# A change to a kernel

A Trainium2 kernel in raw Bass. Each change is traced through the code before it is run; then its result is given, and at the end why.

## The inputs

From the reference program:

~~~python
kernel_name = 'mk_gnn_preln_d2_gnn_r64_dba9a5'
~~~

The reference program's inputs, by name, type and shape:

~~~text
x: float32 [100000, 16]
src: int32 [50000]
dst: int32 [50000]
edge_attr_16: float32 [50000, 16]
edge_attr_8: float32 [50000, 8]
L0_gnn_W1: float32 [8, 64]
L0_gnn_b1: float32 [64]
L0_gnn_W2: float32 [64, 256]
L0_gnn_b2: float32 [256]
L0_gnn_root: float32 [16, 16]
L0_gnn_bias: float32 [16]
L0_gnn_ln_w: float32 [16]
L0_gnn_ln_b: float32 [16]
L1_gnn_W_msg: float32 [16, 256]
L1_gnn_b_msg: float32 [256]
L1_gnn_W_attn: float32 [16, 256]
L1_gnn_b_attn: float32 [256]
~~~

## The kernel

This version passes the check below. Parts that the changes do not touch are left out, as marked.

~~~python
from contextlib import ExitStack
import concourse.bass as bass
from concourse import mybir
F32 = mybir.dt.float32
I32 = mybir.dt.int32
BF16 = mybir.dt.bfloat16
ALU = mybir.AluOpType
ACT = mybir.ActivationFunctionType
X = mybir.AxisListType.X
N = 100000
E = 50000
C = 16
P = 125
T = E // P
CT = 8
CE = CT * P
NCH = T // CT
NP = N // P
NS = NP // NCH
W = C * C
HID = 64
K8 = 8
ENDS = 2 * T
EP = 100
EG = ENDS // EP
SPLITC = E // 8 // (NCH // 2)
NB = 10
NN = NP // NB
EPS = 1e-5
SKIP = float(1 << 20)
BIG = 3.0e38
LINKS1 = 52
STEPS = NCH * 4
class Chain:
    def __init__(self, sem):
        self.sem, self.count, self.loop = sem, 0, None
    def next(self):
        self.count += 1
        if self.loop is None:
            return self.count
        i, first, per = self.loop
        return i * per + (self.count - first * per)
    def enter(self, i, first, per):
        self.loop = (i, first, per)
        self.start = self.count
    def leave(self, times):
        per = self.loop[2]
        assert self.count - self.start == per, (self.count, self.start, per)
        self.count = self.start + times * per
        self.loop = None
def gnn_kernel(nc, x, src_cols, dst, dst_cols, ends, end_cols, ea16T, ea8T, W1, b1, W2, b2, root, bias, ln_w, ln_b,
               Wm, bm, Wa, ba, ident, fold, out, part=2):
    agg_tab = nc.dram_tensor("agg_tab", [N, C + 1], F32, kind="Internal").ap()
    ft_tab = nc.dram_tensor("ft_tab", [N, C], F32, kind="Internal").ap()
    x1_tab = nc.dram_tensor("x1_tab", [N, C], F32, kind="Internal").ap()
    stack_tab = nc.dram_tensor("stack_tab", [6 * C, E], BF16, kind="Internal").ap()
    flag_tab = nc.dram_tensor("flag_tab", [E], F32, kind="Internal").ap()
    row_tab = nc.dram_tensor("row_tab", [4, T, 2, W], F32, kind="Internal").ap()
    with ExitStack() as ctx:
        def sb(name, shape, dt=F32):
            return ctx.enter_context(nc.sbuf_tensor(name, shape, dt))
        def sem(name):
            return ctx.enter_context(nc.semaphore(name))
        def sem2(name):
            return [sem(f"{name}_even"), sem(f"{name}_odd")]
        hb = sb("hb", [P, NP * C])
        ident_sb = sb("ident_sb", [128, 128])
        fold_sb = sb("fold_sb", [128, C])
        w1_sb = sb("w1_sb", [K8, HID])
        b1_sb = sb("b1_sb", [HID, 1])
        w2_sb = sb("w2_sb", [HID + 1, W])
        root_sb = sb("root_sb", [128, 128])
        bias_row = sb("bias_row", [1, 128])
        ones_row = sb("ones_row", [1, P])
        lnw_sb = sb("lnw_sb", [P, C])
        lnb_sb = sb("lnb_sb", [P, C])
        wf_sb = sb("wf_sb", [C + 1, 2 * W])
        wres = sb("wres", [C + 1, 2 * W])
        wpart = sb("wpart", [C + 1, 3, 2 * W], BF16)
        wstack = sb("wstack", [6 * C + 3, 2 * W], BF16)
# ... lines 81 to 86 left out
        ARENA = 27400
        arena = sb("arena", [128, ARENA])
        place = [0]
        def carve(rows, cols, dt=F32):
            words = cols if dt != BF16 else cols // 2
            a = arena[0:rows, place[0]:place[0] + words]
            place[0] += words
            assert place[0] <= ARENA, place[0]
            return a if dt == F32 else a.bitcast(dt)
        rr = carve(P, NP * C)
        base = place[0]
        xin = [carve(P, (CT + NS) * C).rearrange("p (t c) -> p t c", c=C) for _ in range(2)]
        hx = carve(P, (CT + NS) * C).rearrange("p (t c) -> p t c", c=C)
        sq = carve(P, (CT + NS) * C).rearrange("p (t c) -> p t c", c=C)
        st = carve(P, 4 * (CT + NS)).rearrange("p (k t) -> p k t", k=4)
        src0 = [carve(P, CT, I32) for _ in range(2)]
        ea8 = [carve(K8, CE) for _ in range(2)]
        dstb = [carve(P, CE, I32) for _ in range(2)]
        hid = [carve(HID + 1, CE) for _ in range(2)]
# ... lines 106 to 113 left out
        spr = carve(128, SPLITC)
        spb = carve(128, 3 * SPLITC, BF16).rearrange("p (k n) -> p k n", k=3)
        end_seg = carve(EP, EG * (C + 1)).rearrange("p (g c) -> p g c", g=EG)
        top0 = place[0]
        place[0] = 0
        d_i = carve(P, T, I32)
        d_next = carve(P, T, I32)
# ... lines 121 to 157 left out
        MT = [carve(P, 2 * W).rearrange("p (t w) -> p t w", t=2) for _ in range(2)]
# ... lines 159 to 179 left out
        bank = [ctx.enter_context(nc.psum_tensor(f"bank{i}", [128, 512], F32)) for i in range(8)]
        s_const = sem("s_const")
        s_dload = sem("s_dload")
        s_zero = sem("s_zero")
        s_zeroed = sem("s_zeroed")
# ... lines 185 to 187 left out
        s_root0 = sem("s_root0")
        s_ones = sem("s_ones")
        s_pad = sem("s_pad")
        s_wsplit = sem("s_wsplit")
        s_wstack = sem("s_wstack")
        s_dve = sem("s_dve")
        s_act = sem("s_act")
        s_cols = sem("s_cols")
        l0_in = sem2("l0_in")
        l0_got = sem2("l0_got")
        l0_z = sem("l0_z")
        l0_h = sem("l0_h")
        l0_w = sem("l0_w")
        l0_prod = sem("l0_prod")
        l0_hx = sem("l0_hx")
        l0_ht = sem("l0_ht")
        l0_htc = sem("l0_htc")
        l0_root = sem("l0_root")
        l0_rootc = sem("l0_rootc")
        l0_msg = sem("l0_msg")
        l0_seg = sem("l0_seg")
        l0_segc = sem("l0_segc")
# ... lines 210 to 269 left out
        def wait_pos(eng, s, value):
            if not (isinstance(value, int) and value <= 0):
                eng.wait_ge(s, value)
        def valid(i, k):
            return not isinstance(i, int) or 0 <= 8 * i + k < STEPS
        def run_slots(eng, slot, chain=None, links=0):
            turns = STEPS // 8
            for k in range(16):
# ... lines 278 to 289 left out
        def both(a):
            return a.rearrange("p (t w) -> p t w", t=2)
        block = ctx.enter_context(nc.Block())
        def bcast_rows(ap, rows, cols):
            return ap.rearrange("(a n) -> a n", a=1).broadcast_to([rows, cols])
        x_part = x.rearrange("(p n) c -> p (n c)", p=P)
        @block.sync
        def _(sp):
            def load(i, b):
                c = 2 * i + b
                if not (isinstance(i, int) and i == 0):
                    sp.wait_ge(l0_msg, c - 1)
                    sp.wait_ge(l0_seg, c - 1)
                sp.dma_start(src0[b], src_cols[:, bass.ds(c * CT, CT)]).then_inc(l0_in[b], 16)
                sp.dma_start(ea8[b], ea8T[:, bass.ds(c * CE, CE)]).then_inc(l0_in[b], 16)
                sp.dma_start(dstb[b], bcast_rows(dst[bass.ds(c * CE, CE)], P, CE)).then_inc(l0_in[b], 16)
                sp.dma_start(xin[b][:, CT:, :].rearrange("p t c -> p (t c)"),
                             x_part[:, bass.ds(c * NS * C, NS * C)]).then_inc(l0_in[b], 16)
                if b == 1:
                    if not (isinstance(i, int) and i == 0):
                        sp.wait_ge(sp_done, i)
                    sp.dma_start(spx, ea16T.rearrange("c (b n) -> (c b) n", b=8)[:, bass.ds(i * SPLITC, SPLITC)]
                                 ).then_inc(sp_in, 16)
# ... lines 313 to 318 left out
            ):
                sp.dma_start(dst_ap, src_ap).then_inc(s_dload, 16)
            sp.wait_ge(s_pad, 1)
            sp.dma_start(d_next[0:P - 1, :], dst_cols[1:P, :]).then_inc(s_dload, 16)
            for dst_ap, src_ap in (
                (ident_sb[:, :], ident), (fold_sb[:, :], fold), (w1_sb[:, :], W1),
                (b1_sb[:, :], b1.rearrange("(h a) -> h a", a=1)), (w2_sb[0:HID, :], W2),
                (w2_sb[HID:HID + 1, :], b2.rearrange("(a n) -> a n", a=1)),
                (lnw_sb[:, :], bcast_rows(ln_w, P, C)), (lnb_sb[:, :], bcast_rows(ln_b, P, C)),
                (wf_sb[0:C, 0:W], Wm), (wf_sb[0:C, W:2 * W], Wa),
                (wf_sb[C:C + 1, 0:W], bm.rearrange("(a n) -> a n", a=1)),
                (wf_sb[C:C + 1, W:2 * W], ba.rearrange("(a n) -> a n", a=1)),
            ):
                sp.dma_start(dst_ap, src_ap).then_inc(s_const, 16)
            sp.wait_ge(s_root0, 1)
            for n in range(8):
                sp.dma_start(root_sb[n * C:(n + 1) * C, n * C:(n + 1) * C], root).then_inc(s_const, 16)
                sp.dma_start(bias_row[0:1, n * C:(n + 1) * C], bias.rearrange("(a n) -> a n", a=1)).then_inc(s_const, 16)
            load(0, 1)
            with sp.Fori(1, NCH // 2) as i:
                load(i, 0)
                load(i, 1)
            sp.wait_ge(l0_put[0], 128 * (NCH // 2))
            sp.wait_ge(l0_put[1], 128 * (NCH // 2))
            sp.wait_ge(l0_end, 16 * EG)
            sp.wait_ge(l0_rootc, NCH)
            sp.wait_ge(sp_out, 96 * (NCH // 2))
            for k in range(NB):
                if k >= 2:
# ... lines 348 to 357 left out
            def load1(i, k):
                c, b = 2 * i + k // 4, (k % 8) // 4
                wait_pos(sp, l1_A, 8 * (c - 1))
                sp.sem_inc(l1_sp, 1)
                wait_pos(sp, l1_M, 4 * (c - 1))
                sp.sem_inc(l1_sp, 1)
                sp.dma_start(stk[b][0:6 * C, :], stack_tab[:, bass.ds(c * CE, CE)]).then_inc(l1_in[b], 16)
                sp.dma_start(flg[b], bcast_rows(flag_tab[bass.ds(c * CE, CE)], 128, CE)).then_inc(l1_in[b], 16)
                sp.dma_start(dsb[b], bcast_rows(dst[bass.ds(c * CE, CE)], P, CE)).then_inc(l1_in[b], 16)
            def load_idx(i, k):
                c, b = 2 * i + k // 4, (k % 8) // 4
                wait_pos(sp, l1_pre, c - 1)
                sp.sem_inc(l1_sp, 1)
                sp.dma_start(src1[b], src_cols[:, bass.ds(c * CT, CT)]).then_inc(l1_idx[b], 16)
            def rows_of(m, i, k):
                return row_tab[m, bass.ds(16 * i + 2 * k, 2), :, :].rearrange("t q w -> q t w")
# ... lines 374 to 403 left out
            for m in range(4):
                sp.dma_start(rows4[m], row_tab[m, :, :, :].rearrange("t q w -> (t q) w")
                             .rearrange("(g p) w -> p g w", p=EP)).then_inc(b_in, 16)
            sp.wait_ge(l1_put[0], 128 * (NCH // 2))
            sp.wait_ge(l1_put[1], 128 * (NCH // 2))
            sp.wait_ge(b_put, 16 * EG)
            for k in range(NB + 2):
# ... lines 411 to 423 left out
        def _(pool):
            pool.memset(root_sb[:, :], 0.0).then_inc(s_root0, 1)
            pool.memset(zero, 0.0).then_inc(s_zero, 1)
            def gather(i, b):
                pool.wait_ge(l0_in[b], 64 * (i + 1))
                pool.sem_inc(l0_gate, 1)
                for t in range(CT):
                    pool.indirect_dma_start(out=xin[b][:, t, :], out_offset=None, in_=x,
                                            in_offset=bass.IndirectOffsetOnAxis(ap=src0[b][:, t:t + 1], axis=0)
                                            ).then_inc(l0_got[b], 16)
            def scatter(i, b):
                pool.wait_ge(l0_segc, 2 * i + b + 1)
                pool.wait_ge(l0_sc, 2 * i + b + 1)
                pool.sem_inc(l0_gate, 1)
                for t in range(CT):
                    pool.indirect_dma_start(out=agg_tab, out_offset=bass.IndirectOffsetOnAxis(ap=sc0[b][:, t:t + 1], axis=0),
                                            in_=segs[b][:, t, :], in_offset=None,
                                            bounds_check=N - 1, oob_is_err=False).then_inc(l0_put[b], 16)
            gather(0, 0)
            gather(0, 1)
            pool.wait_ge(s_zeroed, 128)
            with pool.Fori(1, NCH // 2) as i:
                gather(i, 0)
                scatter(i - 1, 0)
# ... lines 448 to 450 left out
            scatter(NCH // 2 - 1, 1)
            pool.wait_ge(l0_runc, 1)
            for g in range(EG):
                pool.indirect_dma_start(out=agg_tab, out_offset=bass.IndirectOffsetOnAxis(ap=idx_e[:, g:g + 1], axis=0),
                                        in_=end_seg[:, g, :], in_offset=None,
                                        bounds_check=N - 1, oob_is_err=False).then_inc(l0_end, 16)
            for k in range(NB):
                pool.wait_ge(n_silu, k + 1)
                pool.wait_ge(n_in[k % 2], 32 * (k // 2 + 1))
                pool.tensor_tensor(hb[:, k * NN * C:(k + 1) * NN * C], ns[0].rearrange("p n c -> p (n c)"),
                                   xn[k % 2].rearrange("p n c -> p (n c)"), ALU.add).then_inc(n_x1, 1)
            if part == 1:
                return
            pool.wait_ge(s_zeroed_ft, 128)
            pool.wait_ge(n_out, 16 * NB)
            def gather1(i, d):
                b = d % 2
                pool.wait_ge(l1_idx[b], 16 * (i + d // 2 + 1))
                wait_pos(pool, l1_pre, 2 * i + d - 1)
                pool.sem_inc(l1_gate, 1)
                for t in range(CT):
                    pool.indirect_dma_start(out=rows1[b][:, t, :], out_offset=None, in_=x1_tab,
                                            in_offset=bass.IndirectOffsetOnAxis(ap=src1[b][:, t:t + 1], axis=0)
                                            ).then_inc(l1_got[b], 16)
            def scatter1(i, d):
                b = d % 2
                pool.wait_ge(l1_Fc, 2 * i + d + 1)
                pool.wait_ge(l1_sc, 2 * i + d + 1)
                pool.sem_inc(l1_gate, 1)
                for t in range(CT):
                    pool.indirect_dma_start(out=ft_tab, out_offset=bass.IndirectOffsetOnAxis(ap=sc1[b][:, t:t + 1], axis=0),
                                            in_=fts[b][:, t, :], in_offset=None,
                                            bounds_check=N - 1, oob_is_err=False).then_inc(l1_put[b], 16)
            for c in range(3):
                gather1(0, c)
# ... lines 486 to 491 left out
            for c in range(NCH - 4, NCH):
                scatter1(0, c)
            pool.wait_ge(b_fc, 1)
            for g in range(EG):
                pool.indirect_dma_start(out=ft_tab, out_offset=bass.IndirectOffsetOnAxis(ap=idx_e[:, g:g + 1], axis=0),
                                        in_=end_ft[:, g, :], in_offset=None,
                                        bounds_check=N - 1, oob_is_err=False).then_inc(b_put, 16)
        @block.tensor
        def _(pe):
            pe.wait_ge(s_const, 16 * 28)
            pe.wait_ge(s_ones, 1)
            def weights(i, b, s):
                c = 2 * i + b
                if not (isinstance(i, int) and i == 0 and b == 0 and s < 2):
                    pe.wait_ge(l0_prod, 4 * c + s - 1)
                for k in range(2):
                    t = 2 * s + k
                    ins = pe.matmul(bank[s % 2][0:P, k * W:(k + 1) * W], hid[b][:, t * P:(t + 1) * P], w2_sb[:, :],
                                    start=True, stop=True)
                ins.then_inc(l0_w, 1)
            def chunk(i, b):
                c = 2 * i + b
                pe.wait_ge(l0_in[b], 64 * (i + 1))
                if not (isinstance(i, int) and i == 0 and b == 0):
                    pe.wait_ge(l0_h, c)
                for k in range(2):
                    ins = pe.matmul(bank[2 + k][0:HID, 0:CE // 2], w1_sb[:, :], ea8[b][:, k * CE // 2:(k + 1) * CE // 2],
                                    start=True, stop=True)
                ins.then_inc(l0_z, 1)
                pe.wait_ge(l0_h, c + 1)
                weights(i, b, 0)
                weights(i, b, 1)
                pe.wait_ge(l0_hx, c + 1)
                if not (isinstance(i, int) and i == 0 and b == 0):
                    pe.wait_ge(l0_htc, c)
                for g in range(2):
                    ins = pe.transpose(bank[4][:, g * 128:g * 128 + P],
                                       hx[:, CT + 8 * g:CT + 8 * g + 8, :].rearrange("p t c -> p (t c)"),
                                       ident_sb[0:P, 0:P])
                ins.then_inc(l0_ht, 1)
                weights(i, b, 2)
                weights(i, b, 3)
                pe.wait_ge(l0_htc, c + 1)
                if not (isinstance(i, int) and i == 0 and b == 0):
                    pe.wait_ge(l0_rootc, c)
                for g in range(2):
                    pe.matmul(bank[5][0:P, g * 128:(g + 1) * 128], hT[:, g, :], root_sb[:, :], start=True, stop=False)
                    ins = pe.matmul(bank[5][0:P, g * 128:(g + 1) * 128], ones_row[:, :], bias_row[:, :],
                                    start=False, stop=True)
                ins.then_inc(l0_root, 1)
                pe.wait_ge(l0_msg, c + 1)
                if not (isinstance(i, int) and i == 0 and b == 0):
                    pe.wait_ge(l0_segc, c)
                for t in range(CT):
                    pe.matmul(bank[6][0:P, t * (C + 1):(t + 1) * (C + 1)], S0[b][:, t, :], msg[b][:, t, :],
                              start=True, stop=True)
                    ins = pe.matmul(bank[7][0:C + 1, 2 * t:2 * t + 2], msg[b][:, t, :], S0[b][:, t, 0:P:P - 1],
                                    start=True, stop=True)
                ins.then_inc(l0_seg, 1)
            chunk(0, 0)
            chunk(0, 1)
            with pe.Fori(1, NCH // 2) as i:
                chunk(i, 0)
                chunk(i, 1)
            pe.wait_ge(l0_run, 1)
            for g in range(EG):
                ins = pe.transpose(bank[6][0:EP, g * (C + 1):(g + 1) * (C + 1)], bound0[:, g * EP:(g + 1) * EP],
                                   ident_sb[0:C + 1, 0:C + 1])
            ins.then_inc(l0_runT, 1)
            if part == 1:
                return
            pe.wait_ge(s_wstack, 16 * 9)
            pe.wait_ge(l1_ones, 1)
            pe.wait_ge(l0_runc, 1)
            def edge_weights(i, k):
                b, s = (k % 8) // 4, k % 4
                n = 8 * i + k
                if s == 0:
                    if isinstance(i, int):
                        pe.wait_ge(l1_in[b], 48 * (n // 8 + 1))
                    else:
                        pe.wait_ge(l1_in[b], 48 * (i + k // 8 + 1))
                for t in range(2):
                    wait_pos(pe, l1_e, 2 * n + t - 1)
                    pe.matmul(bank[t][0:P, :], stk[b][:, (2 * s + t) * P:(2 * s + t + 1) * P], wstack[:, :],
                              start=True, stop=True).then_inc(l1_A, 1)
            def slot(i, k):
                if valid(i, k):
# ... lines 580 to 630 left out
            pe.wait_ge(b_row, 2)
            pe.wait_ge(l1_Fc, NCH)
            for j in range(12):
                m, h, r = j // 4, j // 2 % 2, j % 2
# ... lines 635 to 647 left out
        def _(act):
            def clear(tab, w, zeroed):
                eighth = NP * w // 8
                for k in range(8):
                    act.dma_start(tab.rearrange("(p n) c -> p (n c)", p=P)[:, k * eighth:(k + 1) * eighth],
                                  zero[:, 0:eighth]).then_inc(zeroed, 16)
            act.wait_ge(s_zero, 1)
            act.wait_ge(s_dload, 16 * 8)
            clear(agg_tab, C + 1, s_zeroed)
            act.wait_ge(s_flag, 1)
            act.dma_start(flag_tab.rearrange("(p n) -> p n", p=100), dq).then_inc(s_flagst, 16)
            act.wait_ge(s_wsplit, 1)
            for j, k in enumerate((0, 1, 0, 1, 2, 0)):
                act.dma_start(wstack[j * C:(j + 1) * C, :], wpart[0:C, k, :]).then_inc(s_wstack, 16)
            for k in range(3):
                act.dma_start(wstack[6 * C + k:6 * C + k + 1, :], wpart[C:C + 1, k, :]).then_inc(s_wstack, 16)
            act.wait_ge(s_const, 16 * 28)
            act.wait_ge(s_cols, 1)
            act.wait_ge(s_flagst, 16)
            def chunk(i, b):
                c = 2 * i + b
                act.wait_ge(l0_z, c + 1)
                if not (isinstance(i, int) and i == 0):
                    act.wait_ge(l0_w, 4 * (c - 1))
                z = [bank[2 + k][0:HID, 0:CE // 2] for k in range(2)]
                for k in range(2):
                    ins = nc.scalar.activation(hid[b][0:HID, k * CE // 2:(k + 1) * CE // 2], z[k], ACT.Silu,
                                               bias=b1_sb[:, 0:1])
                ins.then_inc(l0_h, 1)
                act.wait_ge(l0_ht, c + 1)
                if not (isinstance(i, int) and i == 0 and b == 0):
                    act.wait_ge(l0_root, c)
                nc.scalar.activation(hT, bank[4][:, 0:256].rearrange("p (g e) -> p g e", g=2)[:, :, 0:P],
                                     ACT.Copy).then_inc(l0_htc, 1)
                act.wait_ge(l0_root, c + 1)
                nc.scalar.activation(rr[:, bass.ds(c * NS * C, NS * C)], bank[5][0:P, 0:NS * C],
                                     ACT.Copy).then_inc(l0_rootc, 1)
                act.wait_ge(l0_seg, c + 1)
                if not (isinstance(i, int) and i == 0):
                    act.wait_ge(l0_put[b], 128 * i)
                nc.scalar.activation(bound0[:, bass.ds(c * 2 * CT, 2 * CT)], bank[7][0:C + 1, 0:2 * CT], ACT.Copy)
                nc.scalar.activation(segs[b].rearrange("p t c -> p (t c)"), bank[6][0:P, 0:CT * (C + 1)],
                                     ACT.Copy).then_inc(l0_segc, 1)
                if b == 1:
                    act.wait_ge(sp_done, i + 1)
                    for j, k in enumerate((0, 0, 1, 1, 0, 2)):
                        act.dma_start(stack_tab[j * C:(j + 1) * C, :].rearrange("c (b n) -> (c b) n", b=8)
                                      [:, bass.ds(i * SPLITC, SPLITC)], spb[:, k, :]).then_inc(sp_out, 16)
            chunk(0, 0)
            chunk(0, 1)
            clear(ft_tab, C, s_zeroed_ft)
            with act.Fori(1, NCH // 2) as i:
                chunk(i, 0)
                chunk(i, 1)
            act.wait_ge(l0_runT, 1)
            nc.scalar.activation(end_seg.rearrange("p g c -> p (g c)"), bank[6][0:EP, 0:EG * (C + 1)],
                                 ACT.Copy).then_inc(l0_runc, 1)
            for k in range(NB):
# ... lines 706 to 708 left out
                if k:
                    act.wait_ge(n_x1, k)
                nc.scalar.activation(ns[0], nz[k % 2], ACT.Silu).then_inc(n_silu, 1)
                if k:
                    act.dma_start(x1_tab.rearrange("(p n) c -> p (n c)", p=P)[:, (k - 1) * NN * C:k * NN * C],
# ... lines 714 to 777 left out
        def _(dve):
            ch = Chain(s_dve)
            V = nc.vector
            def link(ins):
                ins.then_inc(s_dve, 1)
                dve.wait_ge(s_dve, ch.next())
            def rstd(y, v, t, total):
                link(V.tensor_scalar(v, total, 1.0 / C, EPS, ALU.mult, ALU.add))
                link(V.tensor_scalar(y.bitcast(I32), v.bitcast(I32), -0.5, 1597463007.0, ALU.mult, ALU.add))
                for _ in range(3):
                    link(V.scalar_tensor_tensor(t, y, -0.5, v, ALU.mult, ALU.mult))
                    link(V.tensor_tensor(t, t, y, ALU.mult))
                    link(V.scalar_tensor_tensor(y, t, 1.5, y, ALU.add, ALU.mult))
            def wide(a, rows):
                return a.rearrange("p (n a) -> p n a", a=1).broadcast_to([P, rows, C])
            V.memset(d_next, -1).then_inc(s_pad, 1)
# ... lines 794 to 796 left out
            V.memset(ones_row[:, :], 1.0).then_inc(s_ones, 1)
            dve.wait_ge(s_dload, 16 * 8)
            link(V.tensor_copy(c1, d_i))
            link(V.tensor_copy(col_f[:, :, 0, :], c1.rearrange("p (c t) -> p c t", t=CT)))
# ... lines 801 to 821 left out
                                 ALU.is_equal))
            link(V.tensor_scalar(dq, dq, 2.0, -1.0, ALU.mult, ALU.add))
            V.tensor_scalar(dq, dq, BIG, None, ALU.mult).then_inc(s_flag, 1)
            dve.wait_ge(s_const, 16 * 28)
            link(V.tensor_copy(wpart[:, 0, :], wf_sb[:, :]))
            link(V.tensor_tensor(wres[:, :], wf_sb[:, :], wpart[:, 0, :], ALU.subtract))
            link(V.tensor_copy(wpart[:, 1, :], wres[:, :]))
            link(V.tensor_tensor(wres[:, :], wres[:, :], wpart[:, 1, :], ALU.subtract))
            V.tensor_copy(wpart[:, 2, :], wres[:, :]).then_inc(s_wsplit, 1)
            V.memset(sc0[0], 0).then_inc(s_cols, 1)
            R = CT + NS
            def layernorm(xi, b_c):
                tot, v, y, t = (st[:, k, :] for k in range(4))
                link(V.tensor_reduce(tot, xi, X, ALU.add))
                link(V.tensor_scalar(tot, tot, -1.0 / C, None, ALU.mult))
                link(V.tensor_tensor(xi, xi, wide(tot, R), ALU.add))
                link(V.tensor_tensor(sq, xi, xi, ALU.mult))
                link(V.tensor_reduce(tot, sq, X, ALU.add))
                rstd(y, v, t, tot)
                link(V.tensor_tensor(sq, xi, wide(y, R), ALU.mult))
            def chunk(i, b):
                c = 2 * i + b
                dve.wait_ge(l0_got[b], 128 * (i + 1))
                dve.wait_ge(l0_in[b], 64 * (i + 1))
                layernorm(xin[b], c)
                if not (isinstance(i, int) and i == 0 and b == 0):
                    dve.wait_ge(l0_ht, c)
                ins = V.tensor_scalar(hx, sq, 0.0, None, ALU.max)
                ins.then_inc(l0_hx, 1)
                dve.wait_ge(l0_hx, c + 1)
                V.tensor_tensor(hb[:, bass.ds(c * NS * C, NS * C)].rearrange("p (n c) -> p n c", c=C), hx[:, CT:, :],
                                lnb_sb[:, :].rearrange("p (a c) -> p a c", a=1).broadcast_to([P, NS, C]), ALU.add)
                link(V.tensor_copy(dc0, col_f[:, bass.ds(c, 1), 0, :].rearrange("p a t -> p (a t)")))
                if not (isinstance(i, int) and i == 0):
                    dve.wait_ge(l0_seg, c - 1)
                V.tensor_tensor(S0[b], dstb[b].rearrange("p (t e) -> p t e", e=P),
                                dc0.rearrange("p (t a) -> p t a", a=1).broadcast_to([P, CT, P]), ALU.is_equal)
                for s in range(4):
                    dve.wait_ge(l0_w, 4 * c + s + 1)
                    V.tensor_tensor(prod[s % 2].rearrange("p (r o) -> p r o", o=C),
                                    bank[s % 2][0:P, :].rearrange("p (r o) -> p r o", o=C),
                                    hx[:, 2 * s:2 * s + 2, :].rearrange("p t (c a) -> p (t c) a", a=1)
                                    .broadcast_to([P, 2 * C, C]), ALU.mult).then_inc(l0_prod, 1)
                    dve.wait_ge(l0_prod, 4 * c + s + 1)
                    ins = V.tensor_reduce(msg[b][:, 2 * s:2 * s + 2, 0:C],
                                          prod[s % 2].rearrange("p (t i o) -> p t o i", t=2, i=C), X, ALU.add)
                ins.then_inc(l0_msg, 1)
                if not (isinstance(i, int) and i == 0):
                    dve.wait_ge(l0_put[b], 128 * i)
                V.tensor_copy(sc0[b], col_i[:, bass.ds(c, 1), :].rearrange("p a t -> p (a t)")).then_inc(l0_sc, 1)
                if b == 1:
                    dve.wait_ge(sp_in, 16 * (i + 1))
                    if not (isinstance(i, int) and i == 0):
                        dve.wait_ge(sp_out, 96 * i)
                    link(V.tensor_copy(spb[:, 0, :], spx))
                    link(V.tensor_tensor(spr, spx, spb[:, 0, :], ALU.subtract))
                    link(V.tensor_copy(spb[:, 1, :], spr))
                    link(V.tensor_tensor(spr, spr, spb[:, 1, :], ALU.subtract))
                    V.tensor_copy(spb[:, 2, :], spr).then_inc(sp_done, 1)
            before = ch.count
            chunk(0, 0)
            chunk(0, 1)
            per = ch.count - before
            with dve.Fori(1, NCH // 2) as i:
                ch.enter(i, 1, per)
                chunk(i, 0)
                chunk(i, 1)
            ch.leave(NCH // 2 - 1)
            dve.wait_ge(l0_segc, NCH)
            link(V.tensor_tensor(bound0[:, :], bound0[:, :], live_e[0:C + 1, :], ALU.mult))
            V.tensor_tensor_scan(bound0[:, :], same_e[0:C + 1, :], bound0[:, :], 0.0, ALU.mult, ALU.add
                                 ).then_inc(l0_run, 1)
            for k in range(NB):
# ... lines 895 to 903 left out
                link(V.tensor_scalar(tot, tot, -1.0 / C, None, ALU.mult))
                V.tensor_tensor(nt, nt, wide(tot, NN), ALU.add).then_inc(n_sq, 1)
                dve.wait_ge(n_sqd, k + 1)
                link(V.tensor_reduce(tot, nq, X, ALU.add))
# ... lines 908 to 913 left out
                V.tensor_tensor(z, nt, hb[:, k * NN * C:(k + 1) * NN * C].rearrange("p (n c) -> p n c", c=C),
                                ALU.add).then_inc(n_z, 1)
                dve.wait_ge(n_z, k + 1)
            if part == 1:
# ... lines 918 to 922 left out
            def prelude(i, b):
# ... lines 924 to 934 left out
                wait_pos(dve, l1_L, c - 1)
                V.tensor_scalar(h1[b], sq1, 0.0, None, ALU.max).then_inc(l1_pre, 1)
                link(V.tensor_copy(dc1[b], col_f[:, bass.ds(c, 1), :, :].rearrange("p a k t -> p (a k) t")))
            def same_segment(i, b):
                c = 2 * i + b
                wait_pos(dve, l1_F, 4 * (c - 1))
                V.tensor_tensor(Sm[b], dsb[b].rearrange("p (t e) -> p t e", e=P),
                                dc1[b][:, 0, :].rearrange("p (t a) -> p t a", a=1).broadcast_to([P, CT, P]),
                                ALU.is_equal).then_inc(l1_S, 1)
            def slot(i, k):
                if valid(i, k) and k % 4 == 0:
                    prelude(i, k // 4)
                if valid(i, k):
                    n, b, s = 8 * i + k, k // 4, k % 4
                    wait_pos(dve, l1_rowd[k % 2], 16 * (n - 6 - k % 2))
                    for t in range(2):
                        dve.wait_ge(l1_A, 2 * n + t + 1)
                        V.tensor_tensor(En[k % 8][:, t, :, :].rearrange("p m (i o) -> p m i o", o=C),
                                        bank[t][0:P, :].rearrange("p (m i o) -> p m i o", m=2, o=C),
                                        h1[b][:, 2 * s + t, :].rearrange("p (m i o) -> p m i o", m=1, o=1)
                                        .broadcast_to([P, 2, C, C]), ALU.mult).then_inc(l1_e, 1)
                if valid(i, k) and k % 4 == 1:
                    same_segment(i, k // 4)
                if k % 4 == 1 and valid(i, k - 9):
                    c, b = 2 * i + (k - 9) // 4, ((k - 9) % 8) // 4
                    wait_pos(dve, l1_put[b], 128 * (i + (k - 9) // 8))
                    V.tensor_copy(sc1[b], col_i[:, bass.ds(c, 1), :].rearrange("p a t -> p (a t)")).then_inc(l1_sc, 1)
                if valid(i, k - 1):
                    n, b, s, q = 8 * i + k - 1, ((k - 1) % 8) // 4, (k - 1) % 4, (k - 1) % 2
# ... lines 964 to 969 left out
                if valid(i, k - 4):
# ... lines 971 to 974 left out
                    link(V.tensor_tensor(wv[q], at, En[(k - 4) % 8][:, :, 0, :], ALU.mult))
                    V.tensor_reduce(vr[q], wv[q].rearrange("p t (i o) -> p t o i", i=C), X, ALU.add).then_inc(l1_w, 1)
                if valid(i, k - 2):
                    n, q = 8 * i + k - 2, k % 2
# ... lines 979 to 981 left out
                    V.tensor_tensor(dd[q], En[(k - 2) % 8][:, :, 1, :], both(bank[4][0:P, :]),
                                    ALU.subtract).then_inc(l1_d, 1)
            run_slots(dve, slot, ch, LINKS1)
            dve.wait_ge(b_in, 64)
            V.tensor_tensor(rows4[0], rows4[0], rows4[1], ALU.subtract).then_inc(b_row, 1)
            dve.wait_ge(b_Tc, 12)
            dve.wait_ge(l1_Fc, NCH)
            V.tensor_scalar(bm_nf, live_e[:, :], 2.0, -1.0, ALU.mult, ALU.add)
            link(V.tensor_scalar(bm_sf, same_e[:, :], 2.0, -1.0, ALU.mult, ALU.add))
# ... lines 991 to 1010 left out
            for k in range(NB):
                dve.wait_ge(f_in[k % 3], 16 * (k // 3 + 1))
                V.tensor_tensor(fin[k % 3], fin[k % 3], hb[:, k * NN * C:(k + 1) * NN * C], ALU.add).then_inc(f_sum, 1)
_OUTS = [((N, C), 'float32')]
PART = 2
def kernel(**inputs):
# ... lines 1017 to 1024 left out
    sent = {
# ... lines 1026 to 1033 left out
        "fold": _np.tile(_np.eye(C, dtype=_np.float32), (8, 1)),
    }
    arrays, args = {}, []
    for name, value in sent.items():
        value = _np.ascontiguousarray(value)
        arrays[f"in_{name}_dram"] = value
        args.append(nc.dram_tensor(f"in_{name}_dram", value.shape, _mybir.dt.from_np(value.dtype),
                                   kind="ExternalInput").ap())
    for i, (shape, dtype) in enumerate(_OUTS):
        args.append(nc.dram_tensor(f"out_{i}_dram", shape, _mybir.dt.from_np(_np.dtype(dtype)),
# ... lines 1044 to 1048 left out
~~~

## The check

Each version is built for the chip and then run in the instruction-level simulator with its race detector on. The run must end, and the outputs must be finite and agree with the reference within bounds. A version can fail by a data race, a semaphore race, a deadlock, NaN or inf, wrong values, a read of memory that it has not written, or a refusal by the build. The simulator fills memory that was never written with NaN and refuses most reads of bytes that still belong to an earlier tile. The race detector takes semaphore waits and drains, with what follows from them, as order. Queue order serves between TensorE's matmuls and transposes, except in the row-tile case below; on another engine it does not order a compute instruction's write after an earlier compute instruction's read, whatever the distance. It also counts as data races, when nothing orders them, two engines on one PSUM bank and 32-partition quadrant, reads included; two matmuls from different row tiles of one tiling mode into one bank and quadrant; and two Pool instructions in which different Q7 cores both read or both write the same 16 partitions, the cores being counted from each operand's start partition. A wait on an engine's compute instruction covers its earlier compute instructions. Most reads of SBUF or PSUM bytes last written under another tensor's name are refused, padding included.

## Change 1, to the kernel above

~~~diff
--- before.py
+++ after.py
@@ -114,6 +114,7 @@
         spr = carve(128, SPLITC)
         spb = carve(128, 3 * SPLITC, BF16).rearrange("p (k n) -> p k n", k=3)
         end_seg = carve(EP, EG * (C + 1)).rearrange("p (g c) -> p g c", g=EG)
+        cen = carve(128, C)
         top0 = place[0]
         place[0] = 0
         d_i = carve(P, T, I32)
@@ -193,6 +194,10 @@
         s_dve = sem("s_dve")
         s_act = sem("s_act")
         s_cols = sem("s_cols")
+        s_rootl = sem("s_rootl")
+        s_rootok = sem("s_rootok")
+        s_wf = sem("s_wf")
+        l0_x = sem2("l0_x")
         l0_in = sem2("l0_in")
         l0_got = sem2("l0_got")
         l0_z = sem("l0_z")
@@ -298,13 +303,15 @@
             def load(i, b):
                 c = 2 * i + b
                 if not (isinstance(i, int) and i == 0):
+                    sp.wait_ge(l0_hx, c - 1)
+                sp.dma_start(src0[b], src_cols[:, bass.ds(c * CT, CT)]).then_inc(l0_x[b], 16)
+                sp.dma_start(xin[b][:, CT:, :].rearrange("p t c -> p (t c)"),
+                             x_part[:, bass.ds(c * NS * C, NS * C)]).then_inc(l0_x[b], 16)
+                if not (isinstance(i, int) and i == 0):
                     sp.wait_ge(l0_msg, c - 1)
-                    sp.wait_ge(l0_seg, c - 1)
-                sp.dma_start(src0[b], src_cols[:, bass.ds(c * CT, CT)]).then_inc(l0_in[b], 16)
+                    sp.wait_ge(l0_z, c - 1)
                 sp.dma_start(ea8[b], ea8T[:, bass.ds(c * CE, CE)]).then_inc(l0_in[b], 16)
                 sp.dma_start(dstb[b], bcast_rows(dst[bass.ds(c * CE, CE)], P, CE)).then_inc(l0_in[b], 16)
-                sp.dma_start(xin[b][:, CT:, :].rearrange("p t c -> p (t c)"),
-                             x_part[:, bass.ds(c * NS * C, NS * C)]).then_inc(l0_in[b], 16)
                 if b == 1:
                     if not (isinstance(i, int) and i == 0):
                         sp.wait_ge(sp_done, i)
@@ -321,19 +328,11 @@
             sp.wait_ge(s_pad, 1)
             sp.dma_start(d_next[0:P - 1, :], dst_cols[1:P, :]).then_inc(s_dload, 16)
             for dst_ap, src_ap in (
-                (ident_sb[:, :], ident), (fold_sb[:, :], fold), (w1_sb[:, :], W1),
-                (b1_sb[:, :], b1.rearrange("(h a) -> h a", a=1)), (w2_sb[0:HID, :], W2),
-                (w2_sb[HID:HID + 1, :], b2.rearrange("(a n) -> a n", a=1)),
-                (lnw_sb[:, :], bcast_rows(ln_w, P, C)), (lnb_sb[:, :], bcast_rows(ln_b, P, C)),
-                (wf_sb[0:C, 0:W], Wm), (wf_sb[0:C, W:2 * W], Wa),
-                (wf_sb[C:C + 1, 0:W], bm.rearrange("(a n) -> a n", a=1)),
-                (wf_sb[C:C + 1, W:2 * W], ba.rearrange("(a n) -> a n", a=1)),
+                (w1_sb[:, :], W1), (b1_sb[:, :], b1.rearrange("(h a) -> h a", a=1)), (w2_sb[0:HID, :], W2),
+                (w2_sb[HID:HID + 1, :], b2.rearrange("(a n) -> a n", a=1)), (lnb_sb[:, :], bcast_rows(ln_b, P, C)),
+                (ident_sb[:, :], ident),
             ):
                 sp.dma_start(dst_ap, src_ap).then_inc(s_const, 16)
-            sp.wait_ge(s_root0, 1)
-            for n in range(8):
-                sp.dma_start(root_sb[n * C:(n + 1) * C, n * C:(n + 1) * C], root).then_inc(s_const, 16)
-                sp.dma_start(bias_row[0:1, n * C:(n + 1) * C], bias.rearrange("(a n) -> a n", a=1)).then_inc(s_const, 16)
             load(0, 1)
             with sp.Fori(1, NCH // 2) as i:
                 load(i, 0)
@@ -425,13 +424,14 @@
             pool.memset(root_sb[:, :], 0.0).then_inc(s_root0, 1)
             pool.memset(zero, 0.0).then_inc(s_zero, 1)
             def gather(i, b):
-                pool.wait_ge(l0_in[b], 64 * (i + 1))
+                pool.wait_ge(l0_x[b], 32 * (i + 1))
                 pool.sem_inc(l0_gate, 1)
                 for t in range(CT):
                     pool.indirect_dma_start(out=xin[b][:, t, :], out_offset=None, in_=x,
                                             in_offset=bass.IndirectOffsetOnAxis(ap=src0[b][:, t:t + 1], axis=0)
                                             ).then_inc(l0_got[b], 16)
             def scatter(i, b):
+                pool.wait_ge(s_zeroed, 128)
                 pool.wait_ge(l0_segc, 2 * i + b + 1)
                 pool.wait_ge(l0_sc, 2 * i + b + 1)
                 pool.sem_inc(l0_gate, 1)
@@ -441,7 +441,6 @@
                                             bounds_check=N - 1, oob_is_err=False).then_inc(l0_put[b], 16)
             gather(0, 0)
             gather(0, 1)
-            pool.wait_ge(s_zeroed, 128)
             with pool.Fori(1, NCH // 2) as i:
                 gather(i, 0)
                 scatter(i - 1, 0)
@@ -498,7 +497,7 @@
                                         bounds_check=N - 1, oob_is_err=False).then_inc(b_put, 16)
         @block.tensor
         def _(pe):
-            pe.wait_ge(s_const, 16 * 28)
+            pe.wait_ge(s_const, 16 * 6)
             pe.wait_ge(s_ones, 1)
             def weights(i, b, s):
                 c = 2 * i + b
@@ -509,50 +508,56 @@
                     ins = pe.matmul(bank[s % 2][0:P, k * W:(k + 1) * W], hid[b][:, t * P:(t + 1) * P], w2_sb[:, :],
                                     start=True, stop=True)
                 ins.then_inc(l0_w, 1)
-            def chunk(i, b):
-                c = 2 * i + b
-                pe.wait_ge(l0_in[b], 64 * (i + 1))
-                if not (isinstance(i, int) and i == 0 and b == 0):
-                    pe.wait_ge(l0_h, c)
+            def hidden(i, d):
+                b, c = d % 2, 2 * i + d
+                pe.wait_ge(l0_in[b], 32 * (i + d // 2 + 1))
+                wait_pos(pe, l0_h, c)
                 for k in range(2):
                     ins = pe.matmul(bank[2 + k][0:HID, 0:CE // 2], w1_sb[:, :], ea8[b][:, k * CE // 2:(k + 1) * CE // 2],
                                     start=True, stop=True)
                 ins.then_inc(l0_z, 1)
+            def chunk(i, b, last=False):
+                c = 2 * i + b
                 pe.wait_ge(l0_h, c + 1)
-                weights(i, b, 0)
-                weights(i, b, 1)
+                if b == 0 and isinstance(i, int) and i == 0:
+                    pe.wait_ge(s_rootok, 1)
+                for s in range(3):
+                    weights(i, b, s)
                 pe.wait_ge(l0_hx, c + 1)
-                if not (isinstance(i, int) and i == 0 and b == 0):
-                    pe.wait_ge(l0_htc, c)
+                wait_pos(pe, l0_htc, c)
                 for g in range(2):
                     ins = pe.transpose(bank[4][:, g * 128:g * 128 + P],
                                        hx[:, CT + 8 * g:CT + 8 * g + 8, :].rearrange("p t c -> p (t c)"),
                                        ident_sb[0:P, 0:P])
                 ins.then_inc(l0_ht, 1)
-                weights(i, b, 2)
                 weights(i, b, 3)
+                if not last:
+                    hidden(i, b + 1)
                 pe.wait_ge(l0_htc, c + 1)
-                if not (isinstance(i, int) and i == 0 and b == 0):
-                    pe.wait_ge(l0_rootc, c)
+                wait_pos(pe, l0_rootc, c)
+                if b == 0 and isinstance(i, int) and i == 0:
+                    pe.wait_ge(s_rootok, 3)
                 for g in range(2):
                     pe.matmul(bank[5][0:P, g * 128:(g + 1) * 128], hT[:, g, :], root_sb[:, :], start=True, stop=False)
                     ins = pe.matmul(bank[5][0:P, g * 128:(g + 1) * 128], ones_row[:, :], bias_row[:, :],
                                     start=False, stop=True)
                 ins.then_inc(l0_root, 1)
                 pe.wait_ge(l0_msg, c + 1)
-                if not (isinstance(i, int) and i == 0 and b == 0):
-                    pe.wait_ge(l0_segc, c)
+                wait_pos(pe, l0_segc, c)
                 for t in range(CT):
                     pe.matmul(bank[6][0:P, t * (C + 1):(t + 1) * (C + 1)], S0[b][:, t, :], msg[b][:, t, :],
                               start=True, stop=True)
                     ins = pe.matmul(bank[7][0:C + 1, 2 * t:2 * t + 2], msg[b][:, t, :], S0[b][:, t, 0:P:P - 1],
                                     start=True, stop=True)
                 ins.then_inc(l0_seg, 1)
+            hidden(0, 0)
             chunk(0, 0)
             chunk(0, 1)
-            with pe.Fori(1, NCH // 2) as i:
+            with pe.Fori(1, NCH // 2 - 1) as i:
                 chunk(i, 0)
                 chunk(i, 1)
+            chunk(NCH // 2 - 1, 0)
+            chunk(NCH // 2 - 1, 1, last=True)
             pe.wait_ge(l0_run, 1)
             for g in range(EG):
                 ins = pe.transpose(bank[6][0:EP, g * (C + 1):(g + 1) * (C + 1)], bound0[:, g * EP:(g + 1) * EP],
@@ -651,34 +656,40 @@
                 for k in range(8):
                     act.dma_start(tab.rearrange("(p n) c -> p (n c)", p=P)[:, k * eighth:(k + 1) * eighth],
                                   zero[:, 0:eighth]).then_inc(zeroed, 16)
+            act.wait_ge(s_root0, 1)
+            for n in range(8):
+                act.dma_start(root_sb[n * C:(n + 1) * C, n * C:(n + 1) * C], root).then_inc(s_rootl, 16)
+            act.dma_start(bias_row[0:1, :].rearrange("a (n c) -> a n c", c=C),
+                          bias.rearrange("(a b n) -> a b n", a=1, b=1).broadcast_to([1, 8, C])).then_inc(s_rootl, 16)
             act.wait_ge(s_zero, 1)
-            act.wait_ge(s_dload, 16 * 8)
             clear(agg_tab, C + 1, s_zeroed)
+            for dst_ap, src_ap in (
+                (lnw_sb[:, :], bcast_rows(ln_w, P, C)), (fold_sb[:, :], fold), (wf_sb[0:C, 0:W], Wm),
+                (wf_sb[0:C, W:2 * W], Wa), (wf_sb[C:C + 1, 0:W], bm.rearrange("(a n) -> a n", a=1)),
+                (wf_sb[C:C + 1, W:2 * W], ba.rearrange("(a n) -> a n", a=1)),
+            ):
+                act.dma_start(dst_ap, src_ap).then_inc(s_wf, 16)
             act.wait_ge(s_flag, 1)
             act.dma_start(flag_tab.rearrange("(p n) -> p n", p=100), dq).then_inc(s_flagst, 16)
-            act.wait_ge(s_wsplit, 1)
-            for j, k in enumerate((0, 1, 0, 1, 2, 0)):
-                act.dma_start(wstack[j * C:(j + 1) * C, :], wpart[0:C, k, :]).then_inc(s_wstack, 16)
-            for k in range(3):
-                act.dma_start(wstack[6 * C + k:6 * C + k + 1, :], wpart[C:C + 1, k, :]).then_inc(s_wstack, 16)
-            act.wait_ge(s_const, 16 * 28)
+            act.wait_ge(s_const, 16 * 6)
             act.wait_ge(s_cols, 1)
             act.wait_ge(s_flagst, 16)
-            def chunk(i, b):
+            def hidden(i, d):
+                b, c = d % 2, 2 * i + d
+                act.wait_ge(l0_z, c + 1)
+                wait_pos(act, l0_w, 4 * (c - 1))
+                for k in range(2):
+                    ins = nc.scalar.activation(hid[b][0:HID, k * CE // 2:(k + 1) * CE // 2],
+                                               bank[2 + k][0:HID, 0:CE // 2], ACT.Silu, bias=b1_sb[:, 0:1])
+                ins.then_inc(l0_h, 1)
+            def chunk(i, b, last=False):
                 c = 2 * i + b
-                act.wait_ge(l0_z, c + 1)
-                if not (isinstance(i, int) and i == 0):
-                    act.wait_ge(l0_w, 4 * (c - 1))
-                z = [bank[2 + k][0:HID, 0:CE // 2] for k in range(2)]
-                for k in range(2):
-                    ins = nc.scalar.activation(hid[b][0:HID, k * CE // 2:(k + 1) * CE // 2], z[k], ACT.Silu,
-                                               bias=b1_sb[:, 0:1])
-                ins.then_inc(l0_h, 1)
                 act.wait_ge(l0_ht, c + 1)
-                if not (isinstance(i, int) and i == 0 and b == 0):
-                    act.wait_ge(l0_root, c)
+                wait_pos(act, l0_root, c)
                 nc.scalar.activation(hT, bank[4][:, 0:256].rearrange("p (g e) -> p g e", g=2)[:, :, 0:P],
                                      ACT.Copy).then_inc(l0_htc, 1)
+                if not last:
+                    hidden(i, b + 1)
                 act.wait_ge(l0_root, c + 1)
                 nc.scalar.activation(rr[:, bass.ds(c * NS * C, NS * C)], bank[5][0:P, 0:NS * C],
                                      ACT.Copy).then_inc(l0_rootc, 1)
@@ -693,12 +704,20 @@
                     for j, k in enumerate((0, 0, 1, 1, 0, 2)):
                         act.dma_start(stack_tab[j * C:(j + 1) * C, :].rearrange("c (b n) -> (c b) n", b=8)
                                       [:, bass.ds(i * SPLITC, SPLITC)], spb[:, k, :]).then_inc(sp_out, 16)
+            hidden(0, 0)
             chunk(0, 0)
             chunk(0, 1)
             clear(ft_tab, C, s_zeroed_ft)
-            with act.Fori(1, NCH // 2) as i:
+            act.wait_ge(s_wsplit, 1)
+            for j, k in enumerate((0, 1, 0, 1, 2, 0)):
+                act.dma_start(wstack[j * C:(j + 1) * C, :], wpart[0:C, k, :]).then_inc(s_wstack, 16)
+            for k in range(3):
+                act.dma_start(wstack[6 * C + k:6 * C + k + 1, :], wpart[C:C + 1, k, :]).then_inc(s_wstack, 16)
+            with act.Fori(1, NCH // 2 - 1) as i:
                 chunk(i, 0)
                 chunk(i, 1)
+            chunk(NCH // 2 - 1, 0)
+            chunk(NCH // 2 - 1, 1, last=True)
             act.wait_ge(l0_runT, 1)
             nc.scalar.activation(end_seg.rearrange("p g c -> p (g c)"), bank[6][0:EP, 0:EG * (C + 1)],
                                  ACT.Copy).then_inc(l0_runc, 1)
@@ -822,38 +841,43 @@
                                  ALU.is_equal))
             link(V.tensor_scalar(dq, dq, 2.0, -1.0, ALU.mult, ALU.add))
             V.tensor_scalar(dq, dq, BIG, None, ALU.mult).then_inc(s_flag, 1)
-            dve.wait_ge(s_const, 16 * 28)
-            link(V.tensor_copy(wpart[:, 0, :], wf_sb[:, :]))
-            link(V.tensor_tensor(wres[:, :], wf_sb[:, :], wpart[:, 0, :], ALU.subtract))
-            link(V.tensor_copy(wpart[:, 1, :], wres[:, :]))
-            link(V.tensor_tensor(wres[:, :], wres[:, :], wpart[:, 1, :], ALU.subtract))
-            V.tensor_copy(wpart[:, 2, :], wres[:, :]).then_inc(s_wsplit, 1)
             V.memset(sc0[0], 0).then_inc(s_cols, 1)
+            def centre(a, rows, groups, nth):
+                m = cen[0:rows, 0:groups]
+                a3 = a.rearrange("p (g o) -> p g o", o=C)
+                link(V.tensor_reduce(m, a3, X, ALU.add))
+                V.scalar_tensor_tensor(a3, m.rearrange("p (g a) -> p g a", a=1).broadcast_to([rows, groups, C]),
+                                       -1.0 / C, a3, ALU.mult, ALU.add).then_inc(s_rootok, 1)
+                dve.wait_ge(s_rootok, nth)
+            dve.wait_ge(s_const, 16 * 6)
+            centre(w2_sb[:, :], HID + 1, C, 1)
+            dve.wait_ge(s_rootl, 16 * 9)
+            centre(root_sb[:, :], 128, 8, 2)
+            centre(bias_row[:, :], 1, 8, 3)
             R = CT + NS
-            def layernorm(xi, b_c):
+            def layernorm(xi):
                 tot, v, y, t = (st[:, k, :] for k in range(4))
                 link(V.tensor_reduce(tot, xi, X, ALU.add))
-                link(V.tensor_scalar(tot, tot, -1.0 / C, None, ALU.mult))
-                link(V.tensor_tensor(xi, xi, wide(tot, R), ALU.add))
+                link(V.scalar_tensor_tensor(xi, wide(tot, R), -1.0 / C, xi, ALU.mult, ALU.add))
                 link(V.tensor_tensor(sq, xi, xi, ALU.mult))
                 link(V.tensor_reduce(tot, sq, X, ALU.add))
                 rstd(y, v, t, tot)
-                link(V.tensor_tensor(sq, xi, wide(y, R), ALU.mult))
+                return y
             def chunk(i, b):
                 c = 2 * i + b
                 dve.wait_ge(l0_got[b], 128 * (i + 1))
-                dve.wait_ge(l0_in[b], 64 * (i + 1))
-                layernorm(xin[b], c)
+                dve.wait_ge(l0_x[b], 32 * (i + 1))
+                y = layernorm(xin[b])
                 if not (isinstance(i, int) and i == 0 and b == 0):
                     dve.wait_ge(l0_ht, c)
-                ins = V.tensor_scalar(hx, sq, 0.0, None, ALU.max)
-                ins.then_inc(l0_hx, 1)
+                V.scalar_tensor_tensor(hx, xin[b], 0.0, wide(y, R), ALU.max, ALU.mult).then_inc(l0_hx, 1)
                 dve.wait_ge(l0_hx, c + 1)
                 V.tensor_tensor(hb[:, bass.ds(c * NS * C, NS * C)].rearrange("p (n c) -> p n c", c=C), hx[:, CT:, :],
                                 lnb_sb[:, :].rearrange("p (a c) -> p a c", a=1).broadcast_to([P, NS, C]), ALU.add)
                 link(V.tensor_copy(dc0, col_f[:, bass.ds(c, 1), 0, :].rearrange("p a t -> p (a t)")))
                 if not (isinstance(i, int) and i == 0):
                     dve.wait_ge(l0_seg, c - 1)
+                dve.wait_ge(l0_in[b], 32 * (i + 1))
                 V.tensor_tensor(S0[b], dstb[b].rearrange("p (t e) -> p t e", e=P),
                                 dc0.rearrange("p (t a) -> p t a", a=1).broadcast_to([P, CT, P]), ALU.is_equal)
                 for s in range(4):
@@ -882,6 +906,12 @@
             chunk(0, 0)
             chunk(0, 1)
             per = ch.count - before
+            dve.wait_ge(s_wf, 16 * 6)
+            link(V.tensor_copy(wpart[:, 0, :], wf_sb[:, :]))
+            link(V.tensor_tensor(wres[:, :], wf_sb[:, :], wpart[:, 0, :], ALU.subtract))
+            link(V.tensor_copy(wpart[:, 1, :], wres[:, :]))
+            link(V.tensor_tensor(wres[:, :], wres[:, :], wpart[:, 1, :], ALU.subtract))
+            V.tensor_copy(wpart[:, 2, :], wres[:, :]).then_inc(s_wsplit, 1)
             with dve.Fori(1, NCH // 2) as i:
                 ch.enter(i, 1, per)
                 chunk(i, 0)
~~~

### Trace

**1. Hunks in order.**
- Arena: new `cen`, 128×16 fp32.
- New semaphores `s_rootl`, `s_rootok`, `s_wf`, `l0_x[2]`.
- SP `load`: `src0` and `xin[:, CT:]` count on `l0_x` behind `l0_hx`. `ea8` and `dstb` count on `l0_in` (32 a trip) behind `l0_msg` and `l0_z`. The `l0_seg` wait is gone.
- SP constants: six DMAs on `s_const`; the root and bias loads leave.
- Pool: `gather` waits on `l0_x`; the `s_zeroed` wait moves into `scatter`.
- PE: `hidden` (banks 2, 3) runs one chunk ahead, `s_rootok` waits are added, `weights` are reordered, the last trip is peeled.
- ACT: root and bias on `s_rootl`, six loads on `s_wf`, the `s_dload` wait removed, `hidden` ahead, `wstack` DMAs later, the last trip peeled.
- DVE: `centre` on `w2_sb`, `root_sb`, `bias_row`; fused `layernorm` and `hx`; the `l0_in` wait moves; the `wpart` split moves behind chunks 0 and 1.

**2. Counts.** T = 400, NCH = 50, NS = 16, R = 24. `s_const` has six DMAs, 96. `s_rootl` has 8 + 1, 144. `s_wf` has six, 96. All three match their waits. `l0_x[b]` and `l0_in[b]` gain 32 a trip. `cen` adds 64 bytes a partition inside the fixed arena; the total cannot be formed.

**3. SP reloads, c = 2 (i = 1, b = 0).** `sp.wait_ge(l0_hx, 1)` follows the `hx` instruction of chunk 0, now the last reader of `xin[0]`. DVE waited `l0_got[0] >= 128` before it, so the gathers reading `src0[0]` are done. Pool's gathers into `xin[0][:, t]` wait `l0_x[0] >= 64`, which follows the same wait. `ea8[0]` waits `l0_z >= 1`, PE's `hidden` of chunk 0. `dstb[0]` waits `l0_msg >= 1`, which covers the earlier `S0` compare on DVE. SP writes nothing that the segment matmuls read, so losing `l0_seg` opens no hazard. For c = 49 the waits are for 48, all raised by chunk 47.

Can early increments meet `l0_in[0] >= 32`? The loads of chunk 2 wait for `l0_z >= 1` and `l0_msg >= 1`, which follow PE's and DVE's waits on that count. For `l0_x[0] >= 32`, DVE's wait precedes `l0_hx`, and Pool's precedes the gathers behind `l0_got`.

**4. `hidden` ahead.** `hidden(i, 2)` gives b = 0, c = 2i + 2 and `l0_in[0] >= 32(i + 2)`; for i = 0 that is 64, the count after chunk 2's loads. PE waits `l0_h >= c` before rewriting banks 2 and 3. ACT waits `l0_w >= 4(c - 1)`, the four `weights` of chunk c − 2, before rewriting `hid[b]`. `hidden` runs for c = 0..49 on both engines.

**5. A cycle inside chunk c?** PE issues `weights` s = 0, 1, 2, then waits `l0_hx >= c + 1`. s = 2 waits `l0_prod >= 4c + 1`. DVE raises that after `hx`, `l0_seg >= c - 1`, `l0_in` and `l0_w >= 4c + 1`. `hx` needs `l0_ht >= c`, the previous chunk's transposes. s = 3 needs `l0_prod >= 4c + 2`, which needs only `l0_w >= 4c + 2`. PE `hidden(c + 1)` needs SP's loads behind `l0_msg >= c` and `l0_z >= c`, both from earlier work. In PE chunk 1, `hidden` for c = 2 needs `load(1, 0)`, behind `l0_hx`, `l0_msg`, `l0_z` all at 1. ACT issues the `s_wf` loads before its chunks, so DVE's `s_wf` wait is met. Every wait has an earlier raiser, so no cycle forms.

**6. `centre`.** `w2_sb` is 65×256: 16 groups, and `cen[0:65, 0:16]` is written by the reduce and linked before it is read. Each call ends in `dve.wait_ge(s_rootok, nth)`, so the next reduce into `cen` follows the read. PE waits for 1 before the first `weights` and 3 before the root matmuls. All SBUF inputs start at partition 0. ACT's root DMAs wait `s_root0`. Is the arithmetic kept? Every summand loses its mean over the output channel, and line `tot * -1/C` in the node stage points to a layernorm that removes such a shift; the aggregation lines there are left out. `max(x, 0)·y` equals `max(x·y, 0)` for y > 0.

Does `cen` overlap the setup carve that restarts at `place[0] = 0`? Those lines are left out; `cen` sits at the top of the layer-0 region.

**7. The removed `act.wait_ge(s_dload, 16 * 8)`.** `clear` reads `zero` behind `s_zero`. `dq` is read behind `s_flag`, which follows DVE's own `s_dload` wait. `scatter` waits `s_zeroed >= 128` before any write to `agg_tab`, so the clear stays ordered.

**8. Setup buffers alias `rr`.** ACT keeps `s_cols` and `s_flagst` before its first `rr` write, and `s_cols` still follows the flag instruction on DVE. `wpart`, `wres`, `wf_sb` are separate tensors, with `s_wf`, `s_wsplit` and `s_wstack` in sequence.

**9. The `s_dve` chain.** `link` does `then_inc(s_dve, 1)` and waits `ch.next()`. Let B = `before`. `centre` adds three links before B. After chunks 0 and 1 the count is B + per, with per = 2·(4 + 11 + 1) + 4 = 36. The moved split adds four links, so the count is B + 40 at `ch.enter(i, 1, per)`.

In the loop `next` returns `i * per + (count - first * per)`. For the j-th link, count = B + 40 + j, so the value is 36i + B + 4 + j. The semaphore after that link is B + 40 + 36(i − 1) + j = 36i + B + 4 + j. For i = 1, j = 1 both give B + 41; for i = 24, j = 36 both give B + 904. `leave(24)` asserts count − start = 36, which holds, and sets B + 40 + 864 = B + 904. The suspected offset does not arise, because `per` is taken before the four links and `count` carries them.

**10. Neighbours on DVE.** The write of `sq` in chunk c + 1 follows the linked reduce of chunk c. `hx` is rewritten after DVE's `l0_prod >= 4c + 4` wait, which covers the `hb` add and the products. `y` is read by the `hx` instruction and `dve.wait_ge(l0_hx, c + 1)` follows at once. PE's transposes are covered by `l0_ht >= c`.

**11. Banks.** Bank s % 2 is rewritten after `l0_prod >= 4c + s - 1`. For chunk 0, s = 2 waits for 1, the read of bank 0. ACT on banks 2 and 3 waits `l0_z`, attached to the second matmul, and the Trainium skill, "PSUM — Partial Sum Buffer", states that matmuls complete in program order. Banks 4 to 7 keep their waits through `wait_pos`.

**12. Operands.** `scalar_tensor_tensor` with a stride-0 first input is SBUF only, with immediates. The bias DMA repeats its source, which the Trainium skill, "DMA: Bandwidth & Descriptors", allows; each destination element is named once. Peeled calls pass integers and give `l0_in[1] >= 32·25` for c = 49, the total of 25 trips.

**13. Weighing.** No printed line yields a race, a cycle or a count mismatch. The riskiest new access is SP's reload of `xin[b]` and `src0[b]`, closed by `sp.wait_ge(l0_hx, c - 1)`. Remaining doubt lies in lines left out: the placement of `zero` and `cen`, and the node stage that absorbs the centring. The forecast is a pass.

Verdict before the run: it passes the check (chance of passing: 66 in 100).

### Result

The version passed the check.

## Why change 1 passed

A near version failed with a data race:

~~~text
RaceCondition: Single-core race (core 0)
WRITE(arena) without proper synchronization with prior op READ(arena) which is DVE instruction #31, but this WRITE is only synchronized with DVE instructions through #30.
Prior Instruction I-3955 : DVE TensorScalarPtr wait:S[s_dve]>=18 out=[dt.float32@w2_sb_set:[[256, 65], [1, 256]]] in=[dt.float32@arena_set+25301:[[27400, 65], [1, 16], [0, 16]], -0.0625, dt.float32@w2_sb_set:[[256, 65], [1, 256]]] op0=AluOpType.mult reverse0=False op1=AluOpType.add reverse1=False apply_transpose=False is_tensor_scalar_addr=False is_scalar_tensor_tensor=True is_tensor_tensor_scan=False negate_second_output=False  update:S[s_rootok]++1
[cut]
~~~

From that version to this one:

~~~diff
--- before.py
+++ after.py
@@ -843,15 +843,16 @@
             V.tensor_scalar(dq, dq, BIG, None, ALU.mult).then_inc(s_flag, 1)
             V.memset(sc0[0], 0).then_inc(s_cols, 1)
-            def centre(a, rows, groups, done):
+            def centre(a, rows, groups, nth):
                 m = cen[0:rows, 0:groups]
                 a3 = a.rearrange("p (g o) -> p g o", o=C)
                 link(V.tensor_reduce(m, a3, X, ALU.add))
                 V.scalar_tensor_tensor(a3, m.rearrange("p (g a) -> p g a", a=1).broadcast_to([rows, groups, C]),
-                                       -1.0 / C, a3, ALU.mult, ALU.add).then_inc(done, 1)
+                                       -1.0 / C, a3, ALU.mult, ALU.add).then_inc(s_rootok, 1)
+                dve.wait_ge(s_rootok, nth)
             dve.wait_ge(s_const, 16 * 6)
-            centre(w2_sb[:, :], HID + 1, C, s_rootok)
+            centre(w2_sb[:, :], HID + 1, C, 1)
             dve.wait_ge(s_rootl, 16 * 9)
-            centre(root_sb[:, :], 128, 8, s_rootok)
-            centre(bias_row[:, :], 1, 8, s_rootok)
+            centre(root_sb[:, :], 128, 8, 2)
+            centre(bias_row[:, :], 1, 8, 3)
             R = CT + NS
             def layernorm(xi):
~~~

The weakest place is `cen`, one scratch buffer shared by three `centre` calls. Each call reduces into `cen[0:rows, 0:groups]`, then reads it in `scalar_tensor_tensor`. `link` orders that read after its own reduce. Only `dve.wait_ge(s_rootok, nth)` orders the next reduce after the read.

The near version lacks that wait. Its message names the read: I-3955, DVE instruction #31, writing `w2_sb` from `arena_set+25301` over 65 partitions and 16 groups, with -0.0625 = `-1.0 / C`, raising `s_rootok`. That is `centre(w2_sb[:, :], ...)`. The write is cut from the message. It is likely the reduce of `centre(root_sb[:, :], 128, 8, ...)`, which overlaps those 65 partitions in 8 columns. That write was synchronized only through #30, likely the linked reduce. The intervening `dve.wait_ge(s_rootl, 16 * 9)` counts DMAs and does not cover #31.

The rule comes from the check's description, and the message applies it: outside TensorE, queue order does not order a compute instruction's write after an earlier compute instruction's read. The Trainium skill, "VectorE: DVE Perf Modes", measures stale data for a same-engine read after a write, the opposite order. Whether the near version would go wrong on a chip is not run. With the waits at 1, 2 and 3, each reduce follows the previous read; the pass holds for the simulator only.

The trace in hindsight. Step 6 decided it: "Each call ends in `dve.wait_ge(s_rootok, nth)`, so the next reduce into `cen` follows the read." Step 9's 36 links a trip and end value B + 904 recount correctly. Step 13 ranked SP's reload of `xin[b]` and `src0[b]` as riskiest, while the near version's run points to the reuse of `cen`. Step 6 (node-stage layernorm, placement of `cen`), step 7 (placement of `zero`) and step 8 (aliasing of `rr`) rested on left-out lines. The result settles these for the simulator: no race was reported and the centred weights gave values within bounds.

To carry over. When a new helper on VectorE reuses one scratch buffer across calls, check that the engine itself waits on the last reader's semaphore, or on that of a later compute instruction of its own, or on an increment that another engine raises after waiting for one of these, or executes an explicit drain, before the next call's first write; an increment meant for another engine, or a DMA wait in between, does not by itself give that order in the check.
